# A change to a kernel

A Trainium2 kernel in Tile. Each change is traced through the code before it is run; then its result is given, and at the end why.

## The inputs

From the reference program:

~~~python
kernel_name = 'mk_rec_standalone_d1_rec_9f20fc'
def setup_inputs(seed: int = 0):
    np.random.seed(seed)
    _w = jnp.asarray
    def _rec_inputs():
        import jax
        import jax.numpy as jnp
        _rk = jax.random.key(seed)
        r_sparse_embedding = -9.29491e-06 + 0.100016 * jax.random.normal(jax.random.fold_in(_rk, 1), (1024, 39, 64), jnp.float32)
        return r_sparse_embedding
    r_sparse_embedding = _rec_inputs()
    def _L0_rec_setup():
        import jax, jax.numpy as jnp
        import numpy as np
        B, F, E = (2048, 39, 64)
        HID = [64, 64, 64]
        def _cin_layer(Xk, X0, W, b):
            O = W.shape[0]
            Hk, Fdim = (Xk.shape[1], X0.shape[1])
            Wr = W.reshape(O, Hk, Fdim)
            return jnp.einsum('bhe,bfe,ohf->boe', Xk, X0, Wr) + b[None, :, None]
        key = jax.random.key(seed)
        ks = jax.random.split(key, 10)
        x = jax.random.normal(ks[0], (B, F, E), dtype=jnp.float32) * 0.1
        in0, in12 = (F * F, F * HID[0])
        W0 = jax.random.normal(ks[1], (HID[0], in0), dtype=jnp.float32) * 0.02
        b0 = jnp.zeros((HID[0],), dtype=jnp.float32)
        W1 = jax.random.normal(ks[2], (HID[1], in12), dtype=jnp.float32) * 0.02
        b1 = jnp.zeros((HID[1],), dtype=jnp.float32)
        W2 = jax.random.normal(ks[3], (HID[2], in12), dtype=jnp.float32) * 0.02
        b2 = jnp.zeros((HID[2],), dtype=jnp.float32)
        fc_w = jax.random.normal(ks[4], (1, sum(HID)), dtype=jnp.float32) * 0.05
        fc_b = jnp.zeros((1,), dtype=jnp.float32)
        return {'sparse_embedding': x, 'W0': W0, 'b0': b0, 'W1': W1, 'b1': b1, 'W2': W2, 'b2': b2, 'fc_w': fc_w, 'fc_b': fc_b}
    _L0_rec_all = _L0_rec_setup()
    _L0_rec_in = {k: v for k, v in _L0_rec_all.items() if k in ('W0', 'b0', 'W1', 'b1', 'W2', 'b2', 'fc_w', 'fc_b', )}
    del _L0_rec_all
    return {
        "r_sparse_embedding": r_sparse_embedding,
        "L0_rec_W0": _L0_rec_in["W0"],
        "L0_rec_b0": _L0_rec_in["b0"],
        "L0_rec_W1": _L0_rec_in["W1"],
        "L0_rec_b1": _L0_rec_in["b1"],
        "L0_rec_W2": _L0_rec_in["W2"],
        "L0_rec_b2": _L0_rec_in["b2"],
        "L0_rec_fc_w": _L0_rec_in["fc_w"],
        "L0_rec_fc_b": _L0_rec_in["fc_b"],
    }
~~~

## The kernel

This version passes the check below. Parts that the changes do not touch are left out, as marked.

~~~python
from contextlib import ExitStack
from itertools import zip_longest
import concourse.bass as bass
import concourse.tile as tile
from concourse import mybir
from concourse._compat import with_exitstack
F32 = mybir.dt.float32
I32 = mybir.dt.int32
AF = mybir.ActivationFunctionType
ALU = mybir.AluOpType
AX = mybir.AxisListType
B, F, E, H = 1024, 39, 64, 64
FH = F * H
FT = F + 1
NG = 3
K = NG * F
NX = 128 - K
NT = 5
STEP = (0, 2, 2, 3, 1)
BASE = (0, 35, 11, 1, 17)
OFFSET = (0, 1, 3, 2, -1)
ONLY = 9
PAIRS = ((0, 1), (0, 2), (3, 1), (3, 2), (0, 4), (3, 4))
NPAIR = len(PAIRS)
SQUARE = 32
NCHUNK = NPAIR + 2
MM = 512
SUB = 1024
BLK = 2048
NA = 10
NQ = NA // 2
NW = 3
NF = F // NW
BB = BLK // E
SB = SUB // E
NBLK = B // BB
NTAB = 3
NY = 3
TILES = 4
ROWS = 128 // TILES
NPART = NBLK // 2
WHOLE = (0, 1, NPART - 1)
SHIFT = (0, 1, 2, 3, 7, 11, 15, 19)
NK, NG5 = 4, 5
REST = F - ROWS
LEFT = len(SHIFT)
RIGHT = LEFT + 1
NSLOT = RIGHT + NG5
ODD = NK * NG5 + NK
LINEAR = ODD + 1
NTURN = (LINEAR + TILES) // TILES
YB = B // 4
U_STEPS = ((10, -29), (20, -8), (23, -2), (25, -36), (28, 32))
V_STEPS = ((0, -3), (20, 6), (25, 33), (28, -35), (31, -39))
def label(i, row):
    if row < K:
        return (row % F + BASE[i] + STEP[i] * (row // F)) % F
    e = row - K
    if i == NT - 1 and e < ONLY:
        return F
    return 3 * e + (e >= ONLY) + (e > ONLY) + OFFSET[i]
def small_labels(r):
    u = 4 + r + 2 * min(r, 23) + sum(by for at, by in U_STEPS if r >= at)
    return u, u + sum(by for at, by in V_STEPS if r >= at)
def split(labels, taken):
    rows = []
    for row, ab in enumerate(labels):
        key = tuple(sorted(ab))
        if key not in taken:
            taken.add(key)
            rows.append((row, *ab))
    runs = []
    while rows:
        n = 1
        if len(rows) > 1:
            by = [y - x for x, y in zip(rows[0], rows[1])]
            kind = (rows[0][1] == rows[0][2], rows[0][2] == F)
            while (
                n < len(rows)
                and by[0] == 1
                and by[1] > 0
                and by[2] == (0 if kind[1] else by[1])
                and [y - x for x, y in zip(rows[n - 1], rows[n])] == by
                and (rows[n][1] == rows[n][2], rows[n][2] == F) == kind
            ):
                n += 1
        row, p, q = rows[0]
        runs.append((row, n, p, q, by[1] if n > 1 else 1, by[2] if n > 1 else 1))
        rows = rows[n:]
    return runs
_taken = set()
RUNS = [
    split([(label(i, row), label(k, row)) for row in range(128)], _taken) for i, k in PAIRS
]
RUNS.append(split([small_labels(r) for r in range(SQUARE)], _taken))
RUNS.append(split([(small_labels(r)[0], F) for r in range(SQUARE)], _taken))
assert _taken == {(a, b) for a in range(F) for b in range(a, FT)}
assert max(2 * s + b for s, b in zip(STEP, BASE)) <= F
@with_exitstack
def cin_kernel(ctx: ExitStack, tc: tile.TileContext, x, w0t, b0, w1, b1, w2, b2, fc_w, fc_b, out):
    nc = tc.nc
    PSUM = bass.MemoryType.PSUM
    DRAM = bass.MemoryType.DRAM
    const = ctx.enter_context(tc.tile_pool(name="const", bufs=1))
    dram = ctx.enter_context(tc.tile_pool(name="dram", bufs=1, space=DRAM))
    prods = ctx.enter_context(tc.tile_pool(name="prods", bufs=4))
    psum = ctx.enter_context(tc.tile_pool(name="psum", bufs=8, space=PSUM))
    ctx.enter_context(tc.manual_schedule())
    xv = x.rearrange("b f e -> f b e")
    xd = [dram.tile([2 * FT, BLK], F32, name=f"xd{k}") for k in range(NTAB)]
    xh = [dram.tile([F, SUB], F32, name=f"xh{k}") for k in range(2)]
    def bank(name):
        return psum.tile([128, MM], F32, name=name, tag="po")
    def load(n, engine=nc.sync):
        first = n % 2 * FT
        engine.dma_start(
            xd[n // 2 % NTAB][first : first + F].rearrange("f (b e) -> f b e", e=E),
            xv[:, n * BB : (n + 1) * BB, :],
        )
    def behind(work, product):
        if product is not None:
            info = mybir.DependencyInfo(mybir.DependencyClass.Sync, mybir.DependencyReason.DATA)
            tc.add_manual_dep(work.ins, product.ins.name, info, reason="one transfer per product")
    def gather_rows(dst, table, k, product=None):
        work = nc.gpsimd.indirect_dma_start(
            dst, None, table, bass.IndirectOffsetOnAxis(ap=lists[:, k : k + 1], axis=0)
        )
        behind(work, product)
    def issued():
        return nc.gpsimd.memset(flag, 0.0)
    def tiles_of(n):
        return rt[(n + (n // 2 == NPART - 1)) % 2]
    def roll(n, tiles=range(NT), product=None):
        for i in tiles:
            k = n % 2 * NT + i
            gather_rows(tiles_of(n)[:, i], xd[n // 2 % NTAB][: FT if k < NT else 2 * FT], k, product)
    def roll_small(n):
        table = xd[n // 2 % NTAB].rearrange("f (t c) -> (f t) c", c=SUB)
        for k, dst in enumerate((ut, vt)):
            gather_rows(dst[n // 2 % 2], table, 2 * NT + k)
    wa = const.tile([128, NCHUNK, 3 * H], F32, name="wa")
    columns = const.tile([128, 3], F32, name="columns")
    v2 = const.tile([128, 128], F32, name="v2")
    v2v = v2.rearrange("p (low s b) -> p low s b", s=2, b=32)
    twice = const.tile([128, H, 2], F32, name="twice")
    b2s = const.tile([H, 1], F32, name="b2s")
    b1s = const.tile([128, 1], F32, name="b1s")
    b0s = const.tile([128, 1], F32, name="b0s")
    fc0s = columns[:, 1:2]
    fcb = const.tile([NY * 32, 1], F32, name="fcb")
    wfin = const.tile([H + F, 1], F32, name="wfin")
    kfin = const.tile([NY * 32, 1], F32, name="kfin")
    lists = const.tile([128, 2 * NT + 2], I32, name="lists")
    seat = const.tile([128, 1], F32, name="seat")
    place = const.tile([128, 1], I32, name="place")
    narrow = const.tile([128, NSLOT], I32, name="narrow")
    shift_of = const.tile([128, NSLOT], F32, name="shift_of")
    rt = [const.tile([128, NT, BLK], F32, name=f"r{k}") for k in range(2)]
    ut = [const.tile([128, SUB], F32, name=f"u{k}") for k in range(2)]
    vt = [const.tile([128, SUB], F32, name=f"v{k}") for k in range(2)]
    flag = const.tile([1, 1], F32, name="flag")
    ones = const.tile([16, 2, 128], F32, name="ones")
    ones1 = const.tile([16, 2, 128], F32, name="ones1")
    both = const.tile([128, F * FT], F32, name="both")
    pairs = const.tile([128, NCHUNK, 128], F32, name="pairs")
    unit = const.tile([128, 128], F32, name="unit")
    signs = {}
    def product(n, c, cols=slice(0, BLK), p=None):
        if p is None:
            p = prods.tile([128, BLK], F32, name="p", tag="p")
        if c < NPAIR:
            i, k = PAIRS[c]
            r = tiles_of(n)
            done = nc.vector.tensor_tensor(p[:, cols], r[:, i, cols], r[:, k, cols], ALU.mult)
            if (n, c) in signs:
                behind(done, signs.pop((n, c)))
        else:
            nc.vector.tensor_tensor(p[:, 0:SUB], ut[n // 2 % 2], vt[n // 2 % 2], ALU.mult)
        return p
    prep = tc.tile_pool(name="prep", bufs=1)
    with prep as prep:
        w2s = prep.tile([128, FH // 2], F32, name="w2s")
        w1s = prep.tile([128, FH // 2], F32, name="w1s")
        w0s = prep.tile([NW * F, NF * H], F32, name="w0s")
        flat = prep.tile([128, 4, NA, 32], F32, name="flat")
        fcrow = prep.tile([1, 3 * H], F32, name="fcrow")
        fcrow2 = prep.tile([1, 2, H, 2], F32, name="fcrow2")
        fc2 = prep.tile([128, H], F32, name="fc2")
        warm = prep.tile([1, 1], F32, name="warm")
        apart = prep.tile([128, 128], I32, name="apart")
        shifts = prep.tile([128, 3, NT], F32, name="shifts")
        steps_at = prep.tile([128, 2, 5], F32, name="steps_at")
        steps_by = prep.tile([128, 2, 5], F32, name="steps_by")
        lane = prep.tile([128, 1], I32, name="lane")
        parity = prep.tile([128, 2], I32, name="parity")
        mask = prep.tile([128, 2], F32, name="mask")
# ... lines 197 to 200 left out
        nc.vector.memset(wfin[0:H], 1.0)
        nc.sync.dma_start(fcrow, fc_w)
        def load_half(k):
            nc.scalar.dma_start(
                xh[k].rearrange("f (b e) -> b f e", e=E), x[k * SB : (k + 1) * SB]
            )
# ... lines 207 to 212 left out
        nc.gpsimd.iota(apart, pattern=[[1, 128]], base=0, channel_multiplier=-1)
        nc.scalar.copy(warm, warm)
        nc.scalar.copy(
            pairs.rearrange("p c n -> p (c n)"),
            nc.const_aps.tensor(0.0, (128, NCHUNK * 128), F32),
        )
        pv = [bank("pv") for _ in range(2)]
# ... lines 220 to 222 left out
        small = bank("small")
        def spin(n=1, cols=MM // 2):
            for _ in range(n):
                nc.tensor.matmul(
                    idle[:, 0:cols],
                    nc.const_aps.tensor(1.0, (128, 128), F32),
                    nc.const_aps.tensor(1.0, (128, cols), F32),
                    start=True,
                    stop=True,
                )
        spin(3)
        spin(1, MM // 4)
        tmp = prep.tile([128, 16], F32, name="tmp")
        wide = prep.tile([128, 5, NT], F32, name="wide")
        fields_of = prep.tile([128, NT], F32, name="fields_of")
        used = [0]
        def new():
            used[0] += 1
            return tmp[:, used[0] - 1 : used[0]]
        def step(x, at, by, out=None):
            out = new() if out is None else out
            nc.vector.tensor_scalar(out, x, at, by, ALU.is_ge, ALU.mult)
            return out
        def fused(out, x, scalar, y, op0, op1):
            nc.vector.scalar_tensor_tensor(out, x, scalar, y, op0, op1)
        row, j, f0, late, v, extra = (new() for _ in range(6))
# ... lines 249 to 257 left out
        one = ones[0:1, 0, 0:1]
        def double(dst, src):
            for s in range(2):
                nc.gpsimd.tensor_copy(dst[:, :, s], src)
        def turn(dst, row):
            nc.tensor.matmul(dst, row, one, start=True, stop=True)
        def turn_row(h, at, row, k):
            turn(small[h : h + H, at : at + 1], row[:, k * H : k * H + H])
        def turn_twice(at, row, k):
            turn(small[:, at : at + 1], row[:, k].rearrange("p h s -> p (h s)"))
# ... lines 268 to 298 left out
        nc.vector.tensor_scalar(fc2[:, 0::32], mask, first, None, ALU.mult)
        def fill_ones(k, engine, src):
            engine.dma_start(xd[k][F::FT].rearrange("r (p c) -> p r c", c=128), src)
        fill_ones(0, nc.gpsimd, ones)
# ... lines 303 to 309 left out
        both_of = prep.tile([128, 2], F32, name="both_of")
        jumps = prep.tile([128, 2], F32, name="jumps")
# ... lines 312 to 317 left out
        for k, cols in enumerate(halves):
# ... lines 319 to 325 left out
        blocks = prep.tile([128, 2, 320], F32, name="blocks")
# ... lines 327 to 339 left out
        def turn_w0(k):
            n = min(128, NF * H - k * 128)
            nc.tensor.transpose(
                pw[k // 4][0:n, k % 4 * NW * F : (k % 4 + 1) * NW * F],
                w0s[:, k * 128 : k * 128 + n],
                unit[0 : NW * F, 0 : NW * F],
            )
# ... lines 347 to 358 left out
        def spread_v2(u, lo, n):
            rows = slice(H * u, H * u + H)
            nc.tensor.matmul(
                pv[u][:, 0:n],
                twice[rows].rearrange("p h s -> p (h s)"),
                column[rows, lo : lo + n],
                start=True,
                stop=True,
            )
# ... lines 368 to 371 left out
        for u, at, low, lo, n in ((0, 0, 1, 0, 20), (1, 0, 1, 20, 12), (1, 12, 0, 0, 7)):
# ... lines 373 to 433 left out
        first = [prods.tile([128, BLK], F32, name="p", tag="p") for _ in range(3)]
    def weight_rows(c, some=slice(None)):
        for at, n, a, b, sa, sb in RUNS[c][some]:
            out = pairs[:, c, at : at + n]
            def diagonal(p, q, sp, sq):
                at, by = p * FT + q, sp * FT + sq
                return both[:, at : at + by * (n - 1) + 1 : by]
            if b == F or a == b:
                nc.scalar.copy(out, diagonal(a, b, sa, sb))
            else:
                nc.vector.tensor_tensor(
                    out, diagonal(a, b, sa, sb), diagonal(b, a, sb, sa), ALU.add
                )
    def spread(c):
        for n in (SQUARE, 2 * SQUARE):
            nc.scalar.copy(pairs[:, c, n : 2 * n], pairs[:, c, 0:n])
    turned = []
    def weight_turn(c):
        place = len(turned) % 4 * 128
        if not place:
            tr = bank("tr")
        else:
            tr = turned[-1]
        turned.append(tr)
        nc.tensor.transpose(tr[:, place : place + 128], pairs[:, c], unit)
        nc.scalar.copy(wa[:, c, 0 : 2 * H], tr[:, place : place + 2 * H])
        nc.scalar.copy(wa[:, c, 2 * H :], tr[:, place : place + H])
    work = ctx.enter_context(tc.tile_pool(name="work", bufs=2))
    late = ctx.enter_context(tc.tile_pool(name="late", bufs=1))
    ready = ctx.enter_context(tc.tile_pool(name="ready", bufs=4))
    wc = late.tile([128, NTURN, 2 * H], F32, name="wc")
    wn = late.tile([128, TILES, NTURN, 2 * H], F32, name="wn")
    slot_of = late.tile([128, NSLOT], F32, name="slot_of")
    wrap_of = late.tile([128, NSLOT], F32, name="wrap_of")
    lane_of = late.tile([128, 1], I32, name="lane_of")
    scratch = late.tile([128, 4], F32, name="scratch")
    sums = const.tile([H + F, B], F32, name="sums")
    po, g = {}, {}
    def open_block(n):
        if n not in po:
            po[n] = [bank("po") for _ in range(BLK // MM)]
    def multiply(n, c, p, quarters=range(BLK // MM)):
        open_block(n)
        for m in quarters:
            side = m % 2 * H
            nc.tensor.matmul(
                po[n][m],
                wa[:, c, side : side + 2 * H],
                p[:, bass.ts(m, MM)],
                start=n % 2 == 0 and c == 0,
                stop=n % 2 == 1 and c == NPAIR - 1,
            )
    def join(n, p):
        open_block(n + 1)
        def tiles(t, side):
            rows = slice(SQUARE * t, SQUARE * t + SQUARE)
            return rows, po[n + t // 2][2 * t % 4 + side]
        for side in range(2):
            for t in range(4):
                for half in range(2):
                    rows, dst = tiles(t, side)
                    at = (side + half) * H
                    nc.tensor.matmul(
                        dst[half * H : half * H + H],
                        wa[rows, NPAIR, at : at + H],
                        p[rows, bass.ts(side, MM)],
                        start=t >= 2,
                        stop=t < 2 and half == side,
                    )
        for t in range(4):
            for side in range(2):
                rows, dst = tiles(t, side)
                half = (1 - side) * H
                nc.tensor.matmul(
                    dst[half : half + H],
                    wa[rows, NPAIR + 1, H : 2 * H],
                    ut[n // 2 % 2][rows, bass.ts(side, MM)],
                    start=False,
                    stop=t < 2,
                )
    flat_pairs = pairs.rearrange("p c n -> p (c n)")
    def slot_lists():
        i, k, last, back = (scratch[:, m : m + 1] for m in range(4))
        found = []
        def due(do, *args):
            found.append(lambda: do(*args))
        scalar, tensor = nc.vector.tensor_scalar, nc.vector.tensor_tensor
        fused = nc.vector.scalar_tensor_tensor
        due(scalar, lane_of, place, ROWS - 1, None, ALU.bitwise_and)
        due(nc.vector.tensor_copy, i, lane_of)
        due(scalar, k, i, float(REST), None, ALU.is_ge)
        for m in (2, 3):
            due(fused, k, i, float(m * REST), k, ALU.is_ge, ALU.add)
        due(scalar, last, i, float(4 * REST), None, ALU.is_ge)
        due(tensor, k, k, last, ALU.add)
        due(scalar, slot_of, shift_of, i, None, ALU.add)
        due(scalar, back, k, -float(REST), None, ALU.mult)
        due(fused, back, last, -float(F - REST + 3), back, ALU.mult, ALU.add)
        left, right = slot_of[:, LEFT:RIGHT], slot_of[:, RIGHT:]
        due(fused, left, k, 1.0 - REST, left, ALU.mult, ALU.add)
        due(scalar, right, right, back, None, ALU.add)
        due(scalar, wrap_of, slot_of, float(F), -float(F), ALU.is_ge, ALU.mult)
        due(tensor, slot_of, slot_of, wrap_of, ALU.add)
        due(fused, left, last, float(F), left, ALU.mult, ALU.max)
        due(scalar, narrow, slot_of, 2.0, seat, ALU.mult, ALU.add)
        return found
    def cells(a, b, *steps):
        one = both[:, a * FT + b : a * FT + b + 1]
        return bass.AP(one.tensor, one.offset, [list(one.ap[0]), *(list(s) for s in steps)])
    def part_rows():
        def add(out, a, b, *steps):
            return lambda: nc.vector.tensor_tensor(
                out,
                cells(a, b, *((da * FT + db, n) for da, db, n in steps)),
                cells(b, a, *((db * FT + da, n) for da, db, n in steps)),
                ALU.add,
            )
        def copy(out, a, b, *steps):
            return lambda: nc.scalar.copy(
                out, cells(a, b, *((da * FT + db, n) for da, db, n in steps))
            )
        found = []
        for j in range(NG5):
            out = flat_pairs[:, NK * j * ROWS : NK * (j + 1) * ROWS].rearrange(
                "p (k i) -> p k i", i=ROWS
            )
            b = SHIFT[NK - 1 + j]
            n = NK if j else NK - 1
            wrap = min(ROWS, F - b)
            found.append(add(out[:, 0:n, 0:wrap], 0, b, (1, 0, n), (1, 1, wrap)))
            if wrap < ROWS:
                found.append(add(out[:, 0:n, wrap:], wrap, 0, (1, 0, n), (1, 1, ROWS - wrap)))
            if not j:
                found.append(copy(out[:, n], b, b, (1, 1, ROWS)))
        out = flat_pairs[:, NK * NG5 * ROWS : LINEAR * ROWS].rearrange("p (j i) -> p j i", i=ROWS)
        for k in range(NK):
            at = REST * k
            runs = [(0, REST - k), (REST - k, REST)] if k else [(0, REST)]
            for lo, hi in runs:
                a = (ROWS + k + lo) % F
                found.append(
                    add(out[:, 1:, at + lo : at + hi], a, lo, (0, NK, NG5 - 1), (1, 1, hi - lo))
                )
        edge = F - ROWS - SHIFT[NK - 1]
        rest = out[:, 0, 0 : NK * REST].rearrange("p (k t) -> p k t", t=REST)
        n = NK - 1
        found.append(add(rest[:, 0:n, 0:edge], ROWS, F - edge, (1, 0, n), (1, 1, edge)))
        for k in range(n):
            ends = sorted({edge, max(edge, REST - k), REST})
            for lo, hi in zip(ends, ends[1:]):
                found.append(
                    add(rest[:, k, lo:hi], (ROWS + k + lo) % F, lo - edge, (1, 1, hi - lo))
                )
        found.append(copy(rest[:, n, 0:edge], F - edge, F - edge, (1, 1, edge)))
        found.append(copy(rest[:, n, edge:], 0, 0, (1, 1, REST - edge)))
        found.append(copy(out[:, :, NK * REST :], 0, F, (NK, 0, NG5), (1, 0, ROWS - NK * REST)))
        n = NG5 * (ROWS - NK * REST)
        at = LINEAR * ROWS + n - SHIFT[NK]
        found.append(copy(flat_pairs[:, at : at + F - n], n, F, (1, 0, F - n)))
        zeros = flat_pairs[:, LINEAR * ROWS : at]
        found.append(
            lambda: nc.scalar.copy(
                zeros, nc.const_aps.tensor(0.0, (128, zeros.shape[1]), F32)
            )
        )
        return found
    def part_turns():
        turned = both[:, 0 : NTURN * 128]
        nc.vector.transpose(turned, flat_pairs[:, 0 : NTURN * 128])
        turned = turned.rearrange("p (q u i) -> p q u i", u=TILES, i=ROWS)
        quads = [slice(ROWS * u, ROWS * u + ROWS) for u in range(TILES)]
        def copy(dst, src):
            return lambda: nc.scalar.copy(dst, src)
        for u in range(TILES):
            for a in range(TILES):
                yield copy(wc[quads[u], :, quads[a]], turned[quads[a], :, u])
            for s in range(TILES):
                if s != u:
                    yield copy(wn[quads[s], u], wc[quads[u]])
    def slot(k, j):
        alone = {6: ut[0], 7: vt[0], LEFT: ut[1], RIGHT + NK: vt[1]}
        if j in alone:
            return alone[j]
        at = j if j < 6 else 6 + j - RIGHT
        return rt[k % 2].rearrange("p i c -> p (i c)")[:, bass.ts(at, SUB)]
    def slots(k, first, n, side):
        at = 0 if first == 0 else 6
        wide = rt[k % 2].rearrange("p i c -> p (i c)")[:, at * SUB : (at + n) * SUB]
        return wide.rearrange("p (k c) -> p k c", c=SUB)[:, :, bass.ts(side, MM)]
    def gather_slots(k, *which, product=None):
        table = xd[k % NTAB].rearrange("f (t c) -> (f t) c", c=SUB)
        for j in which:
            work = nc.gpsimd.indirect_dma_start(
                slot(k, j),
                None,
                table,
                bass.IndirectOffsetOnAxis(ap=narrow[:, j : j + 1], axis=0),
            )
            behind(work, product)
    def part_product(k, group, side):
        p = prods.tile([128, BLK], F32, name="p", tag="p")
        if group == "odd":
            done = nc.vector.tensor_tensor(
                p[:, 0:SUB], slot(k, LEFT), slot(k, RIGHT + NK), ALU.mult
            )
            return p, [(ODD, 0), (ODD, 1)], done
        one = NK - 1 + group if group < NG5 else LEFT
        many = 0 if group < NG5 else RIGHT
        done = nc.vector.tensor_tensor(
            p.rearrange("p (k c) -> p k c", k=NK),
            slots(k, many, NK, side),
            slot(k, one)[:, bass.ts(side, MM)].unsqueeze(1).to_broadcast([128, NK, MM]),
            ALU.mult,
        )
        return p, [(NK * group + j, side) for j in range(NK)], done
    opened = set()
    def open_part(k, side):
        if 2 * k + side not in po:
            po[2 * k + side] = [bank("po") for _ in range(TILES)]
    def weights(c, s):
        q, u = c // TILES, c % TILES
        rows = slice(ROWS * s, ROWS * s + ROWS)
        return wc[rows, q] if s == u else wn[rows, u, q]
    def part_multiply(k, units, p, last):
        for u, (c, side) in enumerate(units):
            open_part(k, side)
            begin = (k, side) not in opened
            opened.add((k, side))
            for s in range(TILES):
                rows = slice(ROWS * s, ROWS * s + ROWS)
                for half in range(2):
                    kind = (s + side + half) % 2 * H
                    nc.tensor.matmul(
                        po[2 * k + side][s][half * H : half * H + H],
                        weights(c, s)[:, kind : kind + H],
                        p[rows, bass.ts(u, MM)],
                        start=begin,
                        stop=last and u == len(units) - 1,
                    )
    def part_linear(k):
        for s in range(TILES):
            rows = slice(ROWS * s, ROWS * s + ROWS)
            for side in range(2):
                half = (1 - (s + side) % 2) * H
                nc.tensor.matmul(
                    po[2 * k + side][s][half : half + H],
                    weights(LINEAR, s)[:, H : 2 * H],
                    slot(k, NK)[rows, bass.ts(side, MM)],
                    start=False,
                    stop=False,
                )
    def part_fields(k):
        for side in range(2):
            for b in range(2):
                if side:
                    gt = ready.tile([H + F, SUB], F32, name="g", tag="g")
# ... lines 690 to 697 left out
    def part_finish(k, side):
        z = [work.tile([128, MM], F32, name="z", tag="z") for _ in range(2)]
        then = [
            finish_bank(2 * k + side, s, (s + side) % 2, z[s // 2], g[k, side, s // 2], s % 2)
            for s in range(TILES)
        ]
        for do in then:
            do()
    def part_sum(k, side, b, half):
        first = 2 * k * BB + b * BB + (2 * half + side) * (MM // E)
        for e in range(MM // E):
            cell = g[k, side, b][:, half * MM + e * E : half * MM + (e + 1) * E]
            nc.scalar.activation(
                cell, cell, AF.Identity, accum_out=sums[:, first + e : first + e + 1]
            )
    def fields(n):
        g[n] = []
        for m in range(BLK // SUB):
            gt = ready.tile([H + F, SUB], F32, name="g", tag="g")
            nc.scalar.copy(gt[H : H + F], tiles_of(n)[0:F, 0, bass.ts(m, SUB)])
            g[n].append(gt)
    def finish_bank(n, m, odd, z, gt, place):
        one, other = slice(odd * H, odd * H + H), slice(H - odd * H, 2 * H - odd * H)
        nc.scalar.activation(z[one], po[n][m][other], AF.Identity, bias=fc0s[other])
        at = bass.ts(place, MM)
        return lambda: nc.vector.scalar_tensor_tensor(
            gt[0:H, at], po[n][m][one], b0s[one], z[one], ALU.add, ALU.mult
        )
    def finish(n, sum_too=True):
        z = [work.tile([128, MM], F32, name="z", tag="z") for _ in range(BLK // SUB)]
        then = [
            finish_bank(n, m, m % 2, z[m // 2], g[n][m // 2], m % 2) for m in range(BLK // MM)
        ]
        def join_up(k):
            for m in (2 * k, 2 * k + 1):
                then[m]()
        parts = [lambda: join_up(0), lambda: join_up(1)]
        if sum_too:
            parts += [lambda: sum_up(n, 0), lambda: sum_up(n, 1)]
        return parts
    def sum_up(n, m):
        b_at = n * BB + m * SB
        nc.vector.tensor_reduce(
            sums[:, b_at : b_at + SB],
            g[n][m].rearrange("p (b e) -> p b e", e=E),
            AX.X,
            ALU.add,
        )
    def finish_quarter(n, m):
        z = work.tile([128, MM], F32, name="z", tag="z")
        finish_bank(n, m, m % 2, z, g[n][m // 2], m % 2)()
        b_at = n * BB + m * MM // E
        nc.vector.tensor_reduce(
            sums[:, b_at : b_at + MM // E],
            g[n][m // 2][:, bass.ts(m % 2, MM)].rearrange("p (b e) -> p b e", e=E),
            AX.X,
            ALU.add,
        )
    def last_weights(pk):
        for low, at, n in ((1, 0, 32), (0, 32, F - 32)):
            nc.tensor.matmul(
                pk[at : at + n, 0:1], v2v[:, low, 0, 0:n], b1s, start=True, stop=True
            )
        fc1 = v2v[:, 0, 0, F - 32 : FT - 32]
        total = pk[0 : NY * 32, 1:2]
        nc.tensor.matmul(total, b1s.to_broadcast([128, NY * 32]), fc1, start=True, stop=False)
        nc.tensor.matmul(
            total, b2s.to_broadcast([H, NY * 32]), columns[0:H, 2:3], start=False, stop=True
        )
        nc.scalar.copy(wfin[H : H + F], pk[0:F, 0:1])
        nc.scalar.activation(kfin, total, AF.Identity, bias=fcb, scale=float(E))
    AHEAD = 4
    TAIL = 2
    def whole_steps(k):
        n = 2 * k
        return [(n, c) for c in range(NPAIR + 1)] + [(n + 1, c) for c in range(NPAIR)]
    PART = (
        *((0, 0), (1, 0), (0, 1), (1, 1), (2, 0), (2, 1), (3, 0), (3, 1), ("odd", 0)),
        *((4, 0), (5, 0), (4, 1), (5, 1)),
    )
    steps = []
    for k in range(NPART):
        steps += whole_steps(k) if k in WHOLE else [(k, *t) for t in PART]
    over = {at: s[0] for at, s in enumerate(steps) if len(s) == 2 and s[1] == NPAIR - s[0] % 2}
    where = {s: at for at, s in enumerate(steps)}
    spare = [flat_pairs[0 : H + F], both[0 : H + F, 0:SUB]]
    NEXT = (
        *((j,) for j in (*range(6), RIGHT, 6, RIGHT + NK, RIGHT + 1)),
        *((RIGHT + 2, RIGHT + 3), (7,), (LEFT,)),
    )
    PACED = (4, 5)
    first_part = WHOLE[-2] + 1
    last_part = WHOLE[-1] - 1
    p = {}
    for k, (n, c) in enumerate(steps[:3]):
        p[n, c] = first[k]
        if not k:
            weight_rows(c)
        if not k:
            weight_turn(c)
            spin()
        if k < 2:
            for m in range(2):
                product(n, c, slice(m * MM, (m + 1) * MM), p[n, c])
                if not m:
                    weight_rows(steps[k + 1][1])
        else:
            product(n, c, halves[0], p[n, c])
    nc.scalar.copy(columns[0:H, 1:3], small[0:H, 1:3])
    nc.scalar.copy(fc0s[H:128], small[H:128, 1:2])
    for at, (n, c) in enumerate(steps[:3]):
        if at < 2:
            weight_rows(steps[3][1], slice(6 * at, 6 + 6 * at))
        product(n, c, halves[1], p[n, c])
    weight_rows(steps[4][1])
# ... lines 813 to 821 left out
    sums_due = []
    rows_due = []
    ends = []
    rolls_due = []
    turns_due = []
    def whole_step(at, n, c):
        if at == NPAIR - 2:
            nc.scalar.copy(ones1, ones)
            fill_ones(1, nc.sync, ones1)
            for k in (2, 3):
                load(k)
        if (n, c) in ((0, NPAIR - 1), (2, 0)):
            load(2 * n + 4 - n // 2 * 2)
            load(2 * n + 5 - n // 2 * 2)
        quarters = range(BLK // MM)
        if at < 3:
            quarters = quarters[2:]
        if at < NPAIR and at > 1:
            multiply(n, c, p[n, c], quarters[:1])
            weight_turn(steps[at + 1][1])
            quarters = quarters[1:]
            if at == NPAIR - 1:
                multiply(n, c, p[n, c], quarters[:2])
                weight_turn(NPAIR + 1)
                quarters = quarters[2:]
        if (n, c) == (1, 4):
            assert not rows_due
            turns_due.extend(part_turns())
        if c == NPAIR:
            join(n, p.pop((n, c)))
            if n == 2:
                gather_slots(first_part, LEFT, RIGHT + NK, 7, *range(RIGHT, RIGHT + NK))
        else:
            multiply(n, c, p.pop((n, c)), quarters)
        if not at:
            fields(0)
        if at == NPAIR - 2:
            weight_rows(NPAIR + 1)
            for k in (NPAIR, NPAIR + 1):
                spread(k)
        if at == NK:
            for pair in zip_longest(slot_lists(), part_rows()):
                rows_due.extend(do for do in pair if do)
    def part_step(k, group, side):
        step = k, group, side
        tail = group == NG5
        part_multiply(k, units_of.pop(step), p.pop(step), tail)
        if (group, side) == (0, 1):
            part_linear(k)
        if tail:
            part_finish(k, side)
            sums_due.extend((k, side, b, half) for b in range(2) for half in range(2))
    def first_slots():
        for j in range(7):
            gather_slots(first_part, j)
            if 3 <= j < 6:
                signs[3, j - 1] = issued()
    def make(at):
        step = steps[at]
        if len(step) == 2:
            n, c = step
            if NK < at <= NPAIR:
                weight_rows(c)
            p[n, c] = product(n, c)
            if c == NPAIR - 1 and n < 2:
                rolls_due.append(lambda: roll(n + 2))
                if not n:
                    rolls_due.append(lambda: roll_small(2))
            if (n, c) == (2, NPAIR - 1):
                rolls_due.append(first_slots)
            return
        p[step], units_of[step], done = part_product(*step)
        k, at = step[0], PART.index(step[1:])
        if (k, at) in signs:
            behind(done, signs.pop((k, at)))
        if k < last_part:
            gather_slots(k + 1, *NEXT[at], product=done)
            if at + 1 in PACED:
                signs[k, at + 1] = issued()
        elif at < NT:
            roll(2 * NPART - 2, (at,), done)
        elif at == len(PART) - 1:
            roll(2 * NPART - 1)
            roll_small(2 * NPART - 2)
    for at, step in enumerate(steps[:-TAIL]):
        if len(step) == 2:
            whole_step(at, *step)
        else:
            part_step(*step)
        joint = at in over and len(steps[at + 1]) == 3
        if joint:
            for do in finish(over[at], False):
                do()
            sums_due.extend((over[at], m) for m in range(2))
        if at - 1 in over and len(step) == 2:
            fields(over[at - 1] + 1)
            ends.extend(finish(over[at - 1]))
        for do in rows_due[:12]:
            do()
        del rows_due[:12]
        for do in turns_due[:2]:
            do()
        del turns_due[:2]
        if at + AHEAD < len(steps):
            make(at + AHEAD)
        for do in ends[:1]:
            do()
        del ends[:1]
        while at > NK and rolls_due:
            rolls_due.pop(0)()
        if joint:
            room = 0
        elif len(step) == 2:
            room = 1 if sums_due and len(sums_due[0]) == 2 else 2
        else:
            room = PART.index(step[1:]) < 2 * TILES
        for due in sums_due[:room]:
            sums_due.pop(0)
            if len(due) == 2:
                sum_up(*due)
            else:
                part_sum(*due)
            if not sums_due and len(step) == 2:
                fields(step[0])
        if len(step) == 3 and step[1:] == (2, 1):
            part_fields(step[0])
        k = step[0] if len(step) == 3 else step[0] // 2
        if len(step) == 3 and step[1:] == (2, 1) and k + 2 < NPART:
            load(2 * k + 4)
            load(2 * k + 5)
    for m in range(BLK // MM):
        for n, c in steps[-TAIL:]:
# ... lines 954 to 956 left out
    y = const.tile([NY * 32, YB], F32, name="y")
    yl = const.tile([1, YB], F32, name="yl")
    outv = out.rearrange("(t b) o -> t (b o)", b=YB)
    done = YB - MM // E
    py = bank("py")
    for t in range(NY):
        nc.tensor.matmul(
            py[32 * t : 32 * t + 32, 0:YB],
            wfin.to_broadcast([H + F, 32]),
# ... lines 966 to 969 left out
    nc.scalar.activation(y, py[0 : NY * 32, 0:YB], AF.Identity, bias=kfin)
    nc.sync.dma_start(outv[0:NY], y[0 : NY * 32 : 32])
    for lo, hi in ((0, done), (done, YB)):
        py = bank("py")[0:1, 0 : hi - lo]
        nc.tensor.matmul(
            py, wfin, sums[:, NY * YB + lo : NY * YB + hi], start=True, stop=True
        )
# ... lines 977 to 991 left out
):
    import numpy as np
    import concourse.bacc as bacc
    from concourse.bass_utils import run_bass_kernel_spmd
    ins = {
        "x": r_sparse_embedding,
# ... lines 998 to 1008 left out
    for name, a in ins.items():
        a = np.ascontiguousarray(a)
        arrays[f"in_{name}"] = a
        args.append(
            nc.dram_tensor(f"in_{name}", a.shape, mybir.dt.from_np(a.dtype), kind="ExternalInput").ap()
        )
    args.append(nc.dram_tensor("out_y", (B, 1), F32, kind="ExternalOutput").ap())
# ... lines 1016 to 1020 left out
~~~

## The check

Each version is built for the chip and then run in the instruction-level simulator with its race detector on. The run must end, and the outputs must be finite and agree with the reference within bounds. A version can fail by a data race, a semaphore race, a deadlock, NaN or inf, wrong values, a read of memory that it has not written, or a refusal by the build. The simulator fills memory that was never written with NaN and refuses most reads of bytes that still belong to an earlier tile. Tile gives a tile its slot at its first write; tiles of one tag take their slots in the order in which the code first writes them, while other ready work may be reordered; a deadlock over slots is found when the kernel is built.

## Change 1, to the kernel above

~~~diff
--- before.py
+++ after.py
@@ -1,5 +1,4 @@
 from contextlib import ExitStack
-from itertools import zip_longest
 import concourse.bass as bass
 import concourse.tile as tile
 from concourse import mybir
@@ -39,7 +38,7 @@
 TILES = 4
 ROWS = 128 // TILES
 NPART = NBLK // 2
-WHOLE = (0, 1, NPART - 1)
+WHOLE = (0, NPART - 1)
 SHIFT = (0, 1, 2, 3, 7, 11, 15, 19)
 NK, NG5 = 4, 5
 REST = F - ROWS
@@ -129,7 +128,7 @@
     def issued():
         return nc.gpsimd.memset(flag, 0.0)
     def tiles_of(n):
-        return rt[(n + (n // 2 == NPART - 1)) % 2]
+        return rt[n % 2]
     def roll(n, tiles=range(NT), product=None):
         for i in tiles:
             k = n % 2 * NT + i
@@ -171,9 +170,7 @@
         if c < NPAIR:
             i, k = PAIRS[c]
             r = tiles_of(n)
-            done = nc.vector.tensor_tensor(p[:, cols], r[:, i, cols], r[:, k, cols], ALU.mult)
-            if (n, c) in signs:
-                behind(done, signs.pop((n, c)))
+            nc.vector.tensor_tensor(p[:, cols], r[:, i, cols], r[:, k, cols], ALU.mult)
         else:
             nc.vector.tensor_tensor(p[:, 0:SUB], ut[n // 2 % 2], vt[n // 2 % 2], ALU.mult)
         return p
@@ -512,6 +509,7 @@
                     stop=t < 2,
                 )
     flat_pairs = pairs.rearrange("p c n -> p (c n)")
+    few = late.tile([128, NTURN * 128], F32, name="few")
     def slot_lists():
         i, k, last, back = (scratch[:, m : m + 1] for m in range(4))
         found = []
@@ -554,7 +552,7 @@
             )
         found = []
         for j in range(NG5):
-            out = flat_pairs[:, NK * j * ROWS : NK * (j + 1) * ROWS].rearrange(
+            out = few[:, NK * j * ROWS : NK * (j + 1) * ROWS].rearrange(
                 "p (k i) -> p k i", i=ROWS
             )
             b = SHIFT[NK - 1 + j]
@@ -565,7 +563,7 @@
                 found.append(add(out[:, 0:n, wrap:], wrap, 0, (1, 0, n), (1, 1, ROWS - wrap)))
             if not j:
                 found.append(copy(out[:, n], b, b, (1, 1, ROWS)))
-        out = flat_pairs[:, NK * NG5 * ROWS : LINEAR * ROWS].rearrange("p (j i) -> p j i", i=ROWS)
+        out = few[:, NK * NG5 * ROWS : LINEAR * ROWS].rearrange("p (j i) -> p j i", i=ROWS)
         for k in range(NK):
             at = REST * k
             runs = [(0, REST - k), (REST - k, REST)] if k else [(0, REST)]
@@ -589,36 +587,46 @@
         found.append(copy(out[:, :, NK * REST :], 0, F, (NK, 0, NG5), (1, 0, ROWS - NK * REST)))
         n = NG5 * (ROWS - NK * REST)
         at = LINEAR * ROWS + n - SHIFT[NK]
-        found.append(copy(flat_pairs[:, at : at + F - n], n, F, (1, 0, F - n)))
-        zeros = flat_pairs[:, LINEAR * ROWS : at]
-        found.append(
-            lambda: nc.scalar.copy(
-                zeros, nc.const_aps.tensor(0.0, (128, zeros.shape[1]), F32)
-            )
-        )
+        found.append(copy(few[:, at : at + F - n], n, F, (1, 0, F - n)))
+        for zeros in (few[:, LINEAR * ROWS : at], few[:, (LINEAR + 1) * ROWS :]):
+            found.append(
+                lambda zeros=zeros: nc.scalar.copy(
+                    zeros, nc.const_aps.tensor(0.0, (128, zeros.shape[1]), F32)
+                )
+            )
         return found
     def part_turns():
         turned = both[:, 0 : NTURN * 128]
-        nc.vector.transpose(turned, flat_pairs[:, 0 : NTURN * 128])
+        nc.vector.transpose(turned, few)
         turned = turned.rearrange("p (q u i) -> p q u i", u=TILES, i=ROWS)
         quads = [slice(ROWS * u, ROWS * u + ROWS) for u in range(TILES)]
         def copy(dst, src):
             return lambda: nc.scalar.copy(dst, src)
-        for u in range(TILES):
-            for a in range(TILES):
-                yield copy(wc[quads[u], :, quads[a]], turned[quads[a], :, u])
+        def others(u, qs):
             for s in range(TILES):
                 if s != u:
-                    yield copy(wn[quads[s], u], wc[quads[u]])
+                    yield wn[quads[s], u, qs], wc[quads[u], qs]
+        def spread(qs):
+            for u in range(TILES):
+                for dst, src in others(u, qs):
+                    nc.sync.dma_start(dst, src)
+        for qs in (slice(0, 2), slice(2, NTURN)):
+            for u in range(TILES):
+                for a in range(TILES):
+                    yield copy(wc[quads[u], qs, quads[a]], turned[quads[a], qs, u])
+                if not qs.start:
+                    for dst, src in others(u, qs):
+                        yield copy(dst, src)
+        yield lambda: spread(qs)
     def slot(k, j):
         alone = {6: ut[0], 7: vt[0], LEFT: ut[1], RIGHT + NK: vt[1]}
         if j in alone:
             return alone[j]
         at = j if j < 6 else 6 + j - RIGHT
-        return rt[k % 2].rearrange("p i c -> p (i c)")[:, bass.ts(at, SUB)]
+        return rt[(k + 1) % 2].rearrange("p i c -> p (i c)")[:, bass.ts(at, SUB)]
     def slots(k, first, n, side):
         at = 0 if first == 0 else 6
-        wide = rt[k % 2].rearrange("p i c -> p (i c)")[:, at * SUB : (at + n) * SUB]
+        wide = rt[(k + 1) % 2].rearrange("p i c -> p (i c)")[:, at * SUB : (at + n) * SUB]
         return wide.rearrange("p (k c) -> p k c", c=SUB)[:, :, bass.ts(side, MM)]
     def gather_slots(k, *which, product=None):
         table = xd[k % NTAB].rearrange("f (t c) -> (f t) c", c=SUB)
@@ -786,6 +794,7 @@
         *((RIGHT + 2, RIGHT + 3), (7,), (LEFT,)),
     )
     PACED = (4, 5)
+    ROOM = {2: 14, 3: 20, 4: 14, 5: 30}
     first_part = WHOLE[-2] + 1
     last_part = WHOLE[-1] - 1
     p = {}
@@ -830,9 +839,9 @@
             fill_ones(1, nc.sync, ones1)
             for k in (2, 3):
                 load(k)
-        if (n, c) in ((0, NPAIR - 1), (2, 0)):
-            load(2 * n + 4 - n // 2 * 2)
-            load(2 * n + 5 - n // 2 * 2)
+        if (n, c) == (0, NPAIR - 1):
+            for k in (4, 5):
+                load(k)
         quarters = range(BLK // MM)
         if at < 3:
             quarters = quarters[2:]
@@ -844,13 +853,13 @@
                 multiply(n, c, p[n, c], quarters[:2])
                 weight_turn(NPAIR + 1)
                 quarters = quarters[2:]
-        if (n, c) == (1, 4):
+        if (n, c) == (0, NPAIR):
             assert not rows_due
             turns_due.extend(part_turns())
         if c == NPAIR:
             join(n, p.pop((n, c)))
-            if n == 2:
-                gather_slots(first_part, LEFT, RIGHT + NK, 7, *range(RIGHT, RIGHT + NK))
+            if not n:
+                gather_slots(first_part, 6, LEFT, RIGHT + NK, 7, *range(RIGHT, RIGHT + NK))
         else:
             multiply(n, c, p.pop((n, c)), quarters)
         if not at:
@@ -859,9 +868,9 @@
             weight_rows(NPAIR + 1)
             for k in (NPAIR, NPAIR + 1):
                 spread(k)
-        if at == NK:
-            for pair in zip_longest(slot_lists(), part_rows()):
-                rows_due.extend(do for do in pair if do)
+        if at == 2:
+            rows_due.extend(slot_lists())
+            rows_due.extend(part_rows())
     def part_step(k, group, side):
         step = k, group, side
         tail = group == NG5
@@ -871,11 +880,6 @@
         if tail:
             part_finish(k, side)
             sums_due.extend((k, side, b, half) for b in range(2) for half in range(2))
-    def first_slots():
-        for j in range(7):
-            gather_slots(first_part, j)
-            if 3 <= j < 6:
-                signs[3, j - 1] = issued()
     def make(at):
         step = steps[at]
         if len(step) == 2:
@@ -883,12 +887,8 @@
             if NK < at <= NPAIR:
                 weight_rows(c)
             p[n, c] = product(n, c)
-            if c == NPAIR - 1 and n < 2:
-                rolls_due.append(lambda: roll(n + 2))
-                if not n:
-                    rolls_due.append(lambda: roll_small(2))
-            if (n, c) == (2, NPAIR - 1):
-                rolls_due.append(first_slots)
+            if (n, c) == (0, NPAIR - 1):
+                rolls_due.append(lambda: gather_slots(first_part, *range(6)))
             return
         p[step], units_of[step], done = part_product(*step)
         k, at = step[0], PART.index(step[1:])
@@ -916,18 +916,19 @@
         if at - 1 in over and len(step) == 2:
             fields(over[at - 1] + 1)
             ends.extend(finish(over[at - 1]))
-        for do in rows_due[:12]:
+        room = ROOM.get(at, 0)
+        for do in rows_due[:room]:
             do()
-        del rows_due[:12]
-        for do in turns_due[:2]:
+        del rows_due[:room]
+        for do in turns_due[:6]:
             do()
-        del turns_due[:2]
+        del turns_due[:6]
         if at + AHEAD < len(steps):
             make(at + AHEAD)
         for do in ends[:1]:
             do()
         del ends[:1]
-        while at > NK and rolls_due:
+        while at >= NK and rolls_due:
             rolls_due.pop(0)()
         if joint:
             room = 0
~~~

### Trace

1. Hunks in order.
   - `zip_longest` import goes.
   - `WHOLE` becomes `(0, 31)`, so pair 1 (blocks 2, 3) moves from whole to part; `first_part` is 1 and `last_part` stays 30.
   - `tiles_of` is plain `rt[n % 2]`.
   - `product` loses its `signs` wait.
   - A new tile `few` [128, 896] F32 in `late` replaces `flat_pairs` in `part_rows` and `part_turns`; a second zero strip is added.
   - `part_turns` splits `wc`/`wn` into quads 0:2 and 2:7; `wn[..., 2:7]` is filled by sync DMAs.
   - `slot`/`slots` use `rt[(k + 1) % 2]`.
   - `ROOM` paces `rows_due`; loads of blocks 6, 7 at (2,0) go.
   - `turns_due` starts at (0,6), six per step; the first gathers move to steps 4 and 6; `first_slots` goes.

2. Space. `few` adds 3584 B. Const: wa 6144, v2 and twice 1024, rt 81920, ut and vt 16384, ones and ones1 2048, both 6240, pairs 4096, unit 512, sums 8192, y and yl 4096, making 130656. The printed small const tiles, padded to 32 B, add roughly 0.6 KiB. prods is 32768, work 4096, ready 16384; late is 3584 + 14336 + 3584 plus about 200. That makes about 206.8 thousand bytes against about 208 KiB. The Trainium skill's SBUF page gives that usable size. About 6 KB remain, and `prep` is closed before `late` opens.

3. Steps list: at 0..12 is pair 0 ((0,0)..(0,6), (1,0)..(1,5)); 13..25 is part k=1; the parts run on to k=30, and then blocks 62, 63 are whole. `over` holds {6: 0, 12: 1, ...}; the joint case falls at 12, since step 13 has three fields.

4. Is `rows_due` empty at at=6, where `assert not rows_due` stands? `slot_lists` gives 16 entries. `part_rows` gives 9 (group loop) + 7 + 1 + 5 + 2 + 1 + 1 + 2 = 28. The total is 44. `ROOM` runs 14 at 2, 20 at 3, 14 at 4: 48 by at=4. The assert holds, and `narrow` is done at at=3.

5. Is all of `few` written before the transpose at 6? Groups fill 0:640; the five rest rows fill 640:800. Then n = 20 and at = 800 + 20 - 7 = 813, so the copy writes 813:832. The zero strips are 800:813 and 832:896. All 896 columns are written, and `zeros=zeros` binds each strip at definition.

6. The transpose overwrites `both` at at=6. Are there later readers of the old contents? `weight_rows` runs for c=5 at at=1, c=6 at at=2 and c=7 at at=4; `part_rows` ends at 4. None is later.

7. `turns_due`: 4 × (4+3) = 28 entries, then 16, then one `spread`: 45, six a step from at=6, ending at at=13. But `part_step` for at=13 runs before that step's drain. It uses `weights(0..3)`, with q=0; step 14 uses group 1, with q=1. Both lie in slice 0:2, all emitted by at=10. `part_linear` at at=15 needs c=25, q=6, and (2,0) at 17 needs q=2; `spread`, emitted at 13, precedes both. `lambda: spread(qs)` runs after the generator ends, with `qs` = slice(2, 7), as wanted.

8. Is the DMA legal? `wn[quads[s], u, qs]` and `wc[quads[u], qs]` are both [32, 5, 128] in SBUF, with partitions in dim 0. Plain same-dtype copies from SP fit the skill's DMA page. Source writes on ScalarE are traced earlier, and the matmul reads later; Tile places the waits on completion.

9. rt[0] at the early gather: `gather_slots(1, *range(6))` is queued at at=1, in the `make` of (0,5), and popped at at=4. Readers of rt[0] are products (0,0)..(0,5), all traced by then, and `fields(0)` at at=0. Columns 6..9 of rt[0] are gathered at at=6. Its table xd[1] gets `fill_ones(1)`, `load(2)`, `load(3)` in `whole_step` of at=4, before the pop in that iteration. `at >= NK` therefore suffices.

10. Slots 6 and 7 are ut[0] and vt[0]. Product (0,6) is made at at=2 and `join(0)` reads ut[0] at at=6; the gather follows that call. ut[1] and vt[1] have no earlier printed user now.

11. rt[1]: product (1,5) is made at at=8 and `fields(1)` runs at at=7. Part k=2 goes to rt[1]; its first gather is in `make(13)` at at=9. xd[2] was loaded by `load(4)`, `load(5)` at at=5. Its ones row comes from an omitted line; the version before, which passes, already gathers k=2 through xd[2].

12. Blocks 6, 7: with (2,0) gone, does anyone load xd[0] for k=3? The line `load(2 * k + 4)` at k=1, step (2,1), loads 6 and 7 at at=18; gathers for k=3 start in make(26) at at=22. xd[0]'s old readers belong to pair 0 and are traced earlier. Closed.

13. Tail parity: k=30 uses rt[31 % 2] = rt[1]; `roll(62)` during k=30 fills rt[0], last read by k=29. `roll(63)` fills rt[1] at the last PART index, after k=30's products. `part_fields` is partly left out; whether it reads slots cannot be seen.

14. `signs` keys: part entries are set at `(k, at + 1)` and popped by the next product of that k, so none is left waiting. The removed memset waits only paced products; Tile's data dependencies remain.

15. Banks: po[0] and po[1] take eight. po[0] is read out at 7..8 and po[1] at 12, before `open_part` at 13 and 15. Of the four `g` slots, block 0's two are summed by at=10; block 1's sums come at 13 and 14, and part fields follow at 18. Spare writes to `pairs` and `both` come at 18, after the last reads of `turned` at 13.

16. The riskiest access is the `wn` quads 2:7, filled while parts have begun. It is closed by `spread` being emitted at at=13, before the q=6 read at at=15. No fault was found; the remaining doubt is the omitted part of `part_fields`. The forecast is a pass.

Verdict before the run: it passes the check (chance of passing: 88 in 100).

### Result

The version passed the check.

## Why change 1 passed

A near version read memory that it had not written, or went out of bounds:

~~~text
RuntimeError: Attempt to read data for sbuf tensor few_369 (id: 64) accessed memory that's partially uninitialized
~~~

From that version to this one:

~~~diff
--- before.py
+++ after.py
@@ -589,10 +589,10 @@
         at = LINEAR * ROWS + n - SHIFT[NK]
         found.append(copy(few[:, at : at + F - n], n, F, (1, 0, F - n)))
-        zeros = few[:, LINEAR * ROWS : at]
-        found.append(
-            lambda: nc.scalar.copy(
-                zeros, nc.const_aps.tensor(0.0, (128, zeros.shape[1]), F32)
-            )
-        )
+        for zeros in (few[:, LINEAR * ROWS : at], few[:, (LINEAR + 1) * ROWS :]):
+            found.append(
+                lambda zeros=zeros: nc.scalar.copy(
+                    zeros, nc.const_aps.tensor(0.0, (128, zeros.shape[1]), F32)
+                )
+            )
         return found
     def part_turns():
~~~

The easiest place to break is the new tile `few`, [128, `NTURN * 128`]: `LINEAR` is 25 and `NTURN` is 7, so 896 columns, all read by `nc.vector.transpose(turned, few)`. The groups write 0:640, the rest rows 640:800, the last copy 813:832 and the first zero strip 800:813. Only `few[:, (LINEAR + 1) * ROWS :]` writes 832:896.

The near version lacks that strip. Its message, a read of `few_369` that is "partially uninitialized", likely names this transpose, the only printed reader of `few`. The rule comes from the check: the simulator fills unwritten memory with NaN, and a version can fail by a read of it.

In the passing kernel the same function left those columns alone too. There it wrote into `flat_pairs`, a view of `pairs`, which an earlier `nc.scalar.copy` fills whole with 0.0; moving to `few` lost that cover.

The rows are also in time: 16 + 28 = 44 entries against `ROOM` 14 + 20 + 14 = 48 by step 4, and the transpose is issued at step 6. The default argument `zeros=zeros` keeps the two strips apart.

The missing 64 columns are units 26 and 27, which no printed `weights(c, s)` call reaches, since c ends at 25; on a chip that fault looks inert (not run).

The trace in hindsight. The forecast was right. Step 5 decided it: it followed all 896 columns to a writer, including "832:896", the strip the near version lacks. Step 16 ranked the `wn` quads as riskiest; nothing run shows a failure there.

Several numbers are false. Step 2 takes `sums` as 8192 bytes and `y` and `yl` as 4096; with `B` at 1024 they are 4096 and 2048, so the large terms give 199264. The printed small tiles add 512 in const and 192 in `late`, 199968 in all and not "about 206.8 thousand bytes", so about 13 KB remain and not 6. The limit of about 208 KiB holds either way, and the result settles that the build found space. Steps 1, 3 and 13 take `NPART` as 32; with `B` at 1024 it is 16, so `WHOLE` becomes `(0, 15)`, `last_part` is 14, the last whole blocks are 30 and 31, and the rolls of step 13 are `roll(30)` and `roll(31)` during k=14. The parities are the same, so step 13's conclusion stands.

Step 11 rested on a left-out line for the ones rows of xd[2], and steps 13 and 15 on the partly left-out `part_fields`; the pass settles these for the checker only.

To carry over. When a scratch region is moved from a shared, earlier zeroed tile to a fresh one, recount every column the whole-tile reader takes against the writers, padding past the last used unit included.
